# A change to a kernel

A Trainium2 kernel in raw Bass. Each change is traced through the code before it is run; then its result is given, and at the end why.

## The inputs

From the reference program:

~~~python
kernel_name = 'mk_gnn_preln_d2_gnn_r8_1206c7'
~~~

The reference program's inputs, by name, type and shape:

~~~text
x: float32 [12500, 256]
src: int32 [200000]
dst: int32 [200000]
edge_attr_16: float32 [200000, 16]
edge_attr_4: float32 [200000, 4]
L0_gnn_W_up0: float32 [64, 64]
L0_gnn_W_up1: float32 [64, 64]
L0_gnn_M1: float32 [16, 64]
L0_gnn_M2: float32 [64, 64]
L0_gnn_M3: float32 [64, 64]
L0_gnn_M4: float32 [64, 256]
L0_gnn_W_lin0: float32 [64, 64]
L0_gnn_W_lin1: float32 [64, 64]
L0_gnn_Wsc0: float32 [64, 64]
L0_gnn_Wsc1: float32 [64, 64]
L0_gnn_Wc0: float32 [64, 5]
L0_gnn_Wc1: float32 [64, 4]
L0_gnn_WB0: float32 [64, 64]
L0_gnn_WB1: float32 [64, 64]
L0_gnn_gamma0: float32 [64]
L0_gnn_beta0: float32 [64]
L0_gnn_gamma1: float32 [64]
L1_gnn_W1: float32 [256, 256]
L1_gnn_al1: float32 [4, 64]
L1_gnn_ar1: float32 [4, 64]
L1_gnn_b1: float32 [256]
L1_gnn_W2: float32 [256, 256]
L1_gnn_al2: float32 [4, 64]
L1_gnn_ar2: float32 [4, 64]
L1_gnn_b2: float32 [256]
~~~

## The kernel

This version passes the check below. Parts that the changes do not touch are left out, as marked.

~~~python
from contextlib import ExitStack
import numpy as np
import concourse.bass as bass
from concourse import mybir
F32, I32, BF16 = mybir.dt.float32, mybir.dt.int32, mybir.dt.bfloat16
ALU, ACT = mybir.AluOpType, mybir.ActivationFunctionType
X = mybir.AxisListType.X
P = 128
N, E, C, H, HID, R = 12500, 200000, 64, 4, 64, 16
D = 4 * C
NT = -(-N // P)
NP_ = NT * P
# ... lines 13 to 15 left out
HALF = 4 * P
SBT = 32
SB = -(-E // (SBT * P))
T = SB * SBT
EP = T * P
TG = 14
TP = T // TG
CH = EP // P
GR = D + 2 * H
FR = D + H
SPARE = 4
# ... lines 27 to 30 left out
class Signal:
    def __init__(self, sem, per=1, inc=1, ahead=0):
        self.sem, self.per, self.inc, self.base = sem, per, inc, ahead * per * inc
    def at(self, i, k=None, back=0):
        k = (self.per if k is None else k) - back * self.per
        return i * (self.per * self.inc) + (self.base + k * self.inc)
class Count:
    def __init__(self, sem):
        self.sem, self.n = sem, 0
    def up(self, ins):
        ins.then_inc(self.sem, 1)
        self.n += 1
        return self.n
def bc(ap, dim, shape):
    return ap.unsqueeze(dim).to_broadcast(shape)
def col(ap, n):
    return bass.IndirectOffsetOnAxis(ap=ap[:, n:n + 1], axis=0)
# ... lines 48 to 53 left out
def program(nc, a, out):
    q = Shared()
    q.a, q.out, q.sems = a, out, []
    top = ExitStack()
    with top:
# ... lines 59 to 62 left out
        def sb(ctx, name, shape, dt=F32):
            return ctx.enter_context(nc.sbuf_tensor(unique(name), shape, dt))
        def pb(ctx, name, shape, dt=F32):
            return ctx.enter_context(nc.psum_tensor(unique(name), shape, dt))
        def sem(name):
            q.sems.append(nc.alloc_semaphore(name=unique(name)))
            return q.sems[-1]
        def dram(name, shape, dt=F32):
            return nc.dram_tensor(name, shape, dt, kind="Internal").ap()
        q.sb, q.pb, q.sem = sb, pb, sem
        q.table0 = dram("table0", (NP_, D))
        q.table1 = dram("table1", (NP_, FR))
        q.hT_d = dram("hT_d", (P, 2, NP_))
        q.oT_d = dram("oT_d", (NQUAD, P, 4, 2 * P))
        q.x1_d = dram("x1_d", (NP_, D))
        q.er_d = dram("er_d", (NP_, H))
        q.sums0_x = dram("sums0", (8 * P + EP, D))
        q.sums0 = q.sums0_x[8 * P:, :]
        q.spare = 8 * P * D
        q.sums1 = dram("sums1", (EP, GR))
# ... lines 83 to 88 stand in the diff
        q.lastpos = sb(top, "lastpos", [P, T])
        q.whole = sb(top, "whole", [P, T])
        q.start_f = sb(top, "start_f", [P, SB, P], BF16)
        q.start_b = sb(top, "start_b", [P, SB, P], BF16)
# ... lines 93 to 98 left out
        q.cut_f = sb(top, "cut_f", [P, P])
        q.upto = sb(top, "upto", [P, P])
        q.row_idx = sb(top, "row_idx", [P, P], I32)
        q.first_idx = sb(top, "first_idx", [P, P], I32)
# ... lines 103 to 108 stand in the diff
        layer0_edges(nc, q)
        cleared(nc, q)
        stitch(nc, q, q.sums0, D, "s0")
        layer0_update(nc, q)
# ... lines 113 to 120 left out
def structure(nc, q):
    a, sb, pb = q.a, q.sb, q.pb
    line = a["dst_line"]
    with ExitStack() as c:
        ii = sb(c, "ii", [P, P], I32)
        d, dp, dn = (sb(c, n, [TP, TG, P], I32) for n in ("d", "dp", "dn"))
        same, pos, lp = (sb(c, n, [TP, TG, P]) for n in ("same", "pos", "lp"))
# ... lines 128 to 130 left out
        hi, lo = (sb(c, n, [TP, TG]) for n in ("hi", "lo"))
        oh = sb(c, "oh", [TP, 2, TG, P], BF16)
        cnt, cum, zero = (sb(c, n, [P, P]) for n in ("cnt", "cum", "zero"))
        m = [sb(c, f"m{k}", [P, SB, P], I32) for k in range(2)]
# ... lines 135 to 143 stand in the diff
        own = Count(q.sem("st_pool"))
        made = {}
        lay = [(src, dst, g0) for src, dst in ((lp, q.lastpos), (same, q.whole)) for g0 in range(0, TG, 4)]
        flat = lambda x: x[:, :, :].rearrange("p g e -> p (g e)")[:, ::-1]
        with nc.Block() as block:
            @block.gpsimd
            def _(eng):
                eng.iota(ii[:, :], pattern=[[1, P]], base=0, channel_multiplier=0).then_inc(s_io, 1)
                n = own.up(eng.memset(q.ident[:, :], 0.0))
                eng.wait_ge(own.sem, n)
# ... lines 154 to 156 left out
                eng.wait_ge(own.sem, n)
                eng.affine_select(out=q.upper[:, :], in_=q.upper[:, :], compare_op=ALU.is_gt, fill=0.0, base=0,
                                  pattern=[[1, P]], channel_multiplier=-1).then_inc(s_up, 1)
                eng.iota(fi_i[:, :], pattern=[[TP * P, TG]], base=0, channel_multiplier=P).then_inc(s_fi, 1)
                eng.iota(q.node_id[:, :], pattern=[[P, P]], base=0, channel_multiplier=1).then_inc(s_nid, 1)
                eng.wait_ge(s_nid, 1)
            @block.vector
            def _(eng):
# ... lines 165 to 186 left out
                    made["oh"] = dv.up(eng.tensor_tensor(oh[:, j, :, :], bc(v[:, :], 2, [TP, TG, P]),
                                                         bc(q.iota_f[:TP, :], 1, [TP, TG, P]), ALU.is_equal))
# ... lines 189 to 191 left out
                made["lp"] = n = dv.up(eng.tensor_tensor_scan(flat(lp), flat(same), flat(pos), 0.0, ALU.mult, ALU.add))
# ... lines 193 to 208 left out
                eng.wait_ge(dv.sem, f)
                eng.tensor_copy(q.fix_idx[:, :], fi[:, :])
                made["whole"] = dv.up(eng.tensor_copy(same[:, :, :], bc(wh[:, :], 2, [TP, TG, P])))
# ... lines 212 to 217 stand in the diff
                    eng.wait_ge(s_lp, x + 1)
                    made["lay"].append(dv.up(eng.tensor_copy(
                        dst[:, g0 * TP:g1 * TP].rearrange("p (g t) -> p g t", t=TP), ps[x % 2][:, 0:g1 - g0, 0:TP])))
                eng.wait_ge(s_c, 32)
                eng.tensor_tensor(q.samep[:, :], c0[:, :], c1[:, :], ALU.is_equal)
                eng.tensor_copy(q.chunk_node[:, :], c0[:, 0:1])
                for x, mask in enumerate((q.start_f, q.start_b)):
                    if x == 0:
                        eng.wait_ge(s_m0, 64)
                    eng.wait_ge(s_m1, 64 * (x + 1))
# ... lines 228 to 234 left out
            def _(eng):
                view = lambda o: line[o:o + EP].rearrange("(g p e) -> p g e", p=TP, e=P)
                for x, o in ((dp, 0), (d, 1), (dn, 2)):
                    eng.dma_start(x[:, :, :], view(o)).then_inc(s_d, 16)
                for x, o in ((c0, 1), (c1, 0)):
                    eng.dma_start(x[:, :], line[o:o + EP].rearrange("(p e) -> p e", p=P)).then_inc(s_c, 16)
                mview = lambda o: line[o:o + EP].rearrange("(s t e) -> t s e", t=SBT, e=P)
                for h in range(H):
                    eng.dma_start(m[0][h * SBT:(h + 1) * SBT, :, :], mview(1)).then_inc(s_m0, 16)
                for h in range(H):
                    eng.dma_start(m[1][h * SBT:(h + 1) * SBT, :, :], mview(0)).then_inc(s_m1, 16)
                eng.wait_ge(dv.sem, made["z"])
                eng.dma_start(q.er_start.rearrange("(p e) h -> p (e h)", p=P), z[:, :]).then_inc(s_z, 16)
# ... lines 248 to 253 stand in the diff
                eng.wait_ge(dv.sem, made["oh"])
                for g in range(TG):
                    ins = eng.matmul(hist[:, :], oh[:, 0, g, :], oh[:, 1, g, :], start=g == 0, stop=g == TG - 1)
                ins.then_inc(s_hist, 1)
                eng.wait_ge(s_up, 1)
                eng.wait_ge(dv.sem, made["cum"])
                eng.matmul(pre[:, :], q.upper[:, :], cum[:, P - 1:P], start=True, stop=True).then_inc(s_pre, 1)
                eng.wait_ge(s_id, 1)
                eng.wait_ge(dv.sem, made["cut"])
                eng.transpose(hist[:, :], cum[:, :], q.ident[:, :]).then_inc(s_cumT, 1)
                for x, (src, dst, g0) in enumerate(lay):
                    eng.wait_ge(dv.sem, max(made["lp"] if src is lp else made["whole"], made["lay"][x - 2] if x > 1 else 0))
# ... lines 266 to 268 left out
def layer0_nodes(nc, q):
    a, sb, pb = q.a, q.sb, q.pb
    B = 3
    with ExitStack() as c:
# ... lines 273 to 279 left out
        up = [sb(c, f"up{b}", [P, 2, D]) for b in range(B)]
        pT = [pb(c, f"pT{b}", [P, 2, 2 * P]) for b in range(2)]
        pU = [pb(c, f"pU{b}", [P, 2, D]) for b in range(2)]
        s_wz, s_w = q.sem("n0_wz"), q.sem("n0_w")
        s_x, s_tab, s_hts = ([q.sem(f"n0_{n}{b}") for b in range(B)] for n in ("x", "tab", "hts"))
        s_end = [q.sem(f"n0_end{b}") for b in range(2)]
        s_mv, s_rs, s_z, s_le, s_pT, s_h, s_pU, s_up = (q.sem("n0_" + n) for n in ("mv", "rs", "z", "le", "pT", "h", "pU", "up"))
        dv = Count(q.sem("n0_dv"))
        xin = a["x"].rearrange("(i k p) d -> i p k d", k=2, p=P)
        table = q.table0.rearrange("(i k p) d -> i p k d", k=2, p=P)
        with nc.Block() as block:
# ... lines 291 to 314 left out
            def _(eng):
                for i in range(NPAIR):
                    if i > 1:
                        eng.wait_ge(s_le, i - 1)
                    for k in range(2):
                        eng.indirect_dma_start(out=ends[i % 2][:, k, :], out_offset=None, in_=a["dst_rows"],
                                               in_offset=col(q.cut_idx, 2 * i + k)).then_inc(s_end[i % 2], 16)
# ... lines 322 to 398 left out
def node_edges(nc, q):
    sb, pb = q.sb, q.pb
# ... lines 401 to 405 left out
        dv = Count(q.sem("ne_dv"))
# ... lines 407 to 427 left out
            def _(eng):
                eng.wait_ge(s_cut, 1)
                eng.transpose(tr[:, 0, :], cut[:, :], q.ident[:, :]).then_inc(s_cutT, 1)
                eng.wait_ge(s_made, 1)
                for k, x in enumerate((cum, beg, non)):
                    eng.transpose(tr[:, k, :], x[:, :], q.ident[:, :]).then_inc(s_T, 1)
            @block.sync
            def _(eng):
                eng.wait_ge(s_cum, 1)
                eng.dma_start(line(1), cum[:, :]).then_inc(s_out, 16)
                eng.dma_start(q.behind_d[0:1], non[0, 0:1]).then_inc(s_out, 16)
                eng.wait_ge(s_out, 32)
                eng.dma_start(beg[:, :], line(0)).then_inc(s_in, 16)
# ... lines 441 to 675 stand in the diff
    base, skip = (sums, 0) if gat else (q.sums0_x, q.spare)
    CK = T // 4
    with ExitStack() as c:
# ... lines 679 to 690 left out
        s_fac, s_exp, s_al, s_ff, s_dm, s_sum = (q.sem(f"{name}_{n}") for n in ("fac", "exp", "al", "ff", "dm", "sum"))
        s_out, s_fin = (q.sem(f"{name}_{n}") for n in ("out", "fin"))
        dv = Count(q.sem(f"{name}_dv"))
        made = {"used": [], "dme": [], "fu": [], "ou": []}
# ... lines 695 to 699 left out
        with nc.Block() as block:
            @block.sync
            def _(eng):
                eng.dma_start(tl[:, :, :], sums.rearrange("(g p e) c -> p g e c", p=TP, e=P)[:, :, P - 1, :]).then_inc(s_tl, 16)
            @block.vector
            def _(eng):
                made["cb"] = dv.up(eng.memset(cb[:, :, 0:1], 0.0))
                if gat:
# ... lines 708 to 711 left out
                    for x, gs in enumerate([g for g in fours for _ in range(2)]):
                        eng.wait_ge(s_dm, x + 1)
                        dst = (mT, dT)[x % 2]
# ... lines 715 to 815 left out
                def _(eng):
                    for k, x in enumerate((al, gm)):
                        eng.wait_ge(s_fac, k + 1)
                        eng.activation(x[:, :], x[:, :], ACT.Exp).then_inc(s_exp, 1)
                    for k, x in enumerate((hd, cp)):
                        eng.wait_ge(s_al, k + 1)
                        eng.activation(x[:, :, D + H:GR], x[:, :, D + H:GR], ACT.Exp).then_inc(s_exp, 1)
# ... lines 823 to 834 left out
def layer0_update(nc, q):
    a, sb, pb = q.a, q.sb, q.pb
    RB = 3
# ... lines 838 to 855 left out
        s_wz, s_w, s_sw, s_stat = (q.sem("up_" + n) for n in ("wz", "w", "sw", "stat"))
        s_row, s_hs = ([q.sem(f"up_{n}{b}") for b in range(RB)] for n in ("row", "hs"))
        s_st = [q.sem(f"up_st{b}") for b in range(2)]
        s_m, s_pG, s_gT, s_pA, s_sq, s_B, s_pO, s_o, s_bn, s_rt = (q.sem("up_" + n) for n in ("m", "pG", "gT", "pA", "sq", "B", "pO", "o", "bn", "rt"))
        dv = Count(q.sem("up_dv"))
        half = lambda k: slice(k * C, (k + 1) * C)
# ... lines 862 to 877 left out
                def load(g):
                    w = width(g)
                    for k in range(2):
                        n0 = 4 * g * P + k * w
                        for h in range(2):
                            eng.dma_start(hs[g % RB][half(k), h::2, 0:w], q.hT_d[half(h), :, n0:n0 + w]).then_inc(s_hs[g % RB], 16)
# ... lines 884 to 898 left out
            def _(eng):
                for g in range(NQUAD):
                    if g >= RB:
                        eng.wait_ge(s_pG, g - RB + 1)
                    for x, t in enumerate(tiles_of(g)):
                        eng.indirect_dma_start(out=rows[g % RB][:, x, :], out_offset=None, in_=q.sums0_x, element_offset=q.spare,
                                               in_offset=col(q.row_idx, t)).then_inc(s_row[g % RB], 16)
# ... lines 906 to 1049 left out
    a, sb, pb = q.a, q.sb, q.pb
    B = 3
# ... lines 1052 to 1063 left out
        s_w, s_we = q.sem("n1_w"), q.sem("n1_we")
        s_in, s_x1 = ([q.sem(f"n1_{n}{b}") for b in range(B)] for n in ("in", "x1"))
        s_tab, s_sc = ([q.sem(f"n1_{n}{b}") for b in range(2)] for n in ("tab", "sc"))
        s_n, s_pN, s_mv, s_rs, s_z, s_pZ, s_h, s_pF, s_f = (q.sem("n1_" + n) for n in ("n", "pN", "mv", "rs", "z", "pZ", "h", "pF", "f"))
        dv = Count(q.sem("n1_dv"))
# ... lines 1069 to 1075 left out
                def load(g):
                    w = size(g) // 2 * P
                    eng.dma_start(oT[g % B][:, :, 0:w], q.oT_d[g, :, :, 0:w]).then_inc(s_in[g % B], 16)
                    eng.dma_start(x[g % B][:, 0:size(g), :], nodes(a["x"], g)).then_inc(s_in[g % B], 16)
# ... lines 1080 to 1103 left out
            def _(eng):
                for g in range(NQUAD):
                    eng.wait_ge(s_f, g + 1)
                    for i, t in enumerate(tiles_of(g)):
                        eng.indirect_dma_start(out=q.er_start, out_offset=col(q.first_idx, t), in_=f[g % 2][:, i, FR:GR],
                                               in_offset=None, bounds_check=EP - 1, oob_is_err=False).then_inc(s_sc[g % 2], 16)
                for b in range(2):
                    eng.wait_ge(s_sc[b], scattered(NQUAD - 1 - (NQUAD - 1 - b) % 2))
# ... lines 1112 to 1161 left out
                def features(g):
                    eng.wait_ge(s_h, g + 1)
                    if g > 0:
                        eng.wait_ge(s_f, g)
                    for i in range(size(g)):
                        for j in range(2):
                            ins = eng.matmul(pF[:, i, 0:GR], hT[g % 2][:, j, i * P:(i + 1) * P], we[:, j, :], start=j == 0, stop=j == 1)
                    ins.then_inc(s_pF, 1)
# ... lines 1170 to 1210 left out
    a, sb, pb = q.a, q.sb, q.pb
    B = 3
    with ExitStack() as c:
        bias = sb(c, "bias", [P, D])
# ... lines 1215 to 1221 left out
        dv = Count(q.sem(f"o{n}_dv"))
# ... lines 1223 to 1237 left out
            s_x1, s_out = ([q.sem(f"o{n}_{y}{b}") for b in range(B)] for y in ("x1", "out"))
# ... lines 1239 to 1371 left out
                    def features(g):
                        eng.wait_ge(s_h, g + 1)
                        if g > 0:
                            eng.wait_ge(s_f, g)
                        for i in range(size(g)):
                            for j in range(2):
                                ins = eng.matmul(pF[:, i, 0:GR], hT[g % 2][:, j, i * P:(i + 1) * P], we[:, j, :], start=j == 0, stop=j == 1)
                        ins.then_inc(s_pF, 1)
# ... lines 1380 to 1386 left out
    sb = q.sb
# ... lines 1388 to 1393 left out
            def _(eng):
                eng.indirect_dma_start(out=ini[:, :], out_offset=None, in_=q.er_d, in_offset=col(q.chunk_node, 0)).then_inc(s_ini, 16)
            @block.sync
            def _(eng):
                eng.dma_start(ch[:, :, :].rearrange("p e h -> p (e h)"), q.er_start.rearrange("(p e) h -> p (e h)", p=P)).then_inc(s_ch, 16)
                for h in range(H):
                    eng.wait_ge(s_held, h + 1)
                    eng.dma_start(q.er_edge.rearrange("h (p e) -> h p e", p=P)[h, :, :], held[:, h, :]).then_inc(s_out, 16)
                eng.wait_ge(s_out, 16 * H)
            @block.vector
            def _(eng):
                eng.wait_ge(s_ini, 16)
                eng.wait_ge(s_ch, 16)
                for h in range(H):
                    eng.tensor_tensor_scan(held[:, h, :], q.samep[:, :], ch[:, :, h], ini[:, h:h + 1], ALU.mult, ALU.add).then_inc(s_held, 1)
def gat_edges(nc, q, n):
    a, sb, pb = q.a, q.sb, q.pb
    NQ = SBT // 4
    with ExitStack() as c:
        er = sb(c, f"er_g{n}", [P, SB, P])
        ix = sb(c, f"ix_g{n}", [P, 2, SBT], I32)
        gb = sb(c, f"gb_g{n}", [P, 2, SBT, FR])
# ... lines 1416 to 1418 left out
        sel = sb(c, f"sel_g{n}", [P, 2, 4, P])
        ost = sb(c, f"ost_g{n}", [P, 2, 4, GR])
        pE = pb(c, f"pE{n}", [P, P])
        pW = pb(c, f"pW{n}", [P, 2, P])
        po = [pb(c, f"po{k}_{n}", [P, 2, 512]) for k in range(2)]
        nm = lambda x: f"{x}_g{n}"
        s_er = q.sem(nm("er"))
        s_ix = [Signal(q.sem(nm(f"ix{p}")), inc=16) for p in range(2)]
        s_g = [Signal(q.sem(nm(f"g{p}")), per=SBT, inc=16) for p in range(2)]
        s_elc = Signal(q.sem(nm("elc")))
        s_elT = Signal(q.sem(nm("elT")))
        s_d = Signal(q.sem(nm("d")))
        s_w = Signal(q.sem(nm("w")))
        s_wT = Signal(q.sem(nm("wT")))
        s_we = Signal(q.sem(nm("we")))
        s_msg = Signal(q.sem(nm("msg")), per=NQ)
        s_sum = Signal(q.sem(nm("sum")), per=2 * NQ, ahead=2)
        s_ev = Signal(q.sem(nm("ev")), per=2 * NQ, ahead=1)
        s_st = [Signal(q.sem(nm(f"st{p}")), per=NQ // 2, inc=16, ahead=1) for p in range(2)]
        dv = Signal(q.sem(nm("dv")), per=6)
        out_v = q.sums1.rearrange("(b j p) c -> b p j c", j=4, p=P)
        def over(eng, body, first=None):
            if first:
                first()
            with eng.Fori(0, SB // 2) as i:
                for p in range(2):
                    body(i * 2 + p, i, p, False)
            body(SB - 1, SB // 2, 0, True)
        assert SB % 2 == 1
        PREP = (NQ - 2, NQ - 1)
        with nc.Block() as block:
# ... lines 1450 to 1512 left out
            def _(eng):
# ... lines 1514 to 1527 left out
                def body(s, i, p, last):
# ... lines 1529 to 1540 left out
            def _(eng):
# ... lines 1542 to 1558 left out
                def body(s, i, p, last):
                    eng.wait_ge(s_we.sem, s_we.at(s))
                    for k in range(1, NQ + 1):
# ... lines 1562 to 1566 left out
                        eng.tensor_tensor(f, f, bc(gb[:, p, tl, D:FR], 3, [P, 4, H, C]), ALU.mult).then_inc(s_msg.sem, 1)
# ... lines 1568 to 1570 left out
def kernel(**inputs):
# ... lines 1572 to 1577 left out
    src, dst = _np.asarray(inputs["src"]), _np.asarray(inputs["dst"])
# ... lines 1579 to 1581 left out
    rbf = _np.concatenate([_np.asarray(inputs["edge_attr_16"]), _np.zeros((pad + SPARE * 1024, R), _np.float32)])
    sh = _np.concatenate([_np.asarray(inputs["edge_attr_4"]), _np.zeros((pad + SPARE * 1024, 4), _np.float32)])
    arrays = {
        "x": _np.concatenate([x, _np.zeros((NP_ - N, D), x.dtype)]),
# ... lines 1586 to 1592 stand in the diff
        if k[:2] in ("L0", "L1"):
            arrays[k] = _np.asarray(v)
    arrays["L1_gnn_W1"] = by_plane(arrays["L1_gnn_W1"].T).T
# ... lines 1596 to 1602 left out
~~~

## The check

Each version is built for the chip and then run in the instruction-level simulator with its race detector on. The run must end, and the outputs must be finite and agree with the reference within bounds. A version can fail by a data race, a semaphore race, a deadlock, NaN or inf, wrong values, a read of memory that it has not written, or a refusal by the build. The simulator fills memory that was never written with NaN and refuses most reads of bytes that still belong to an earlier tile. The race detector takes semaphore waits and drains, with what follows from them, as order. Queue order serves between TensorE's matmuls and transposes, except in the row-tile case below; on another engine it does not order a compute instruction's write after an earlier compute instruction's read, whatever the distance. It also counts as data races, when nothing orders them, two engines on one PSUM bank and 32-partition quadrant, reads included; two matmuls from different row tiles of one tiling mode into one bank and quadrant; and two Pool instructions in which different Q7 cores both read or both write the same 16 partitions, the cores being counted from each operand's start partition. A wait on an engine's compute instruction covers its earlier compute instructions. Most reads of SBUF or PSUM bytes last written under another tensor's name are refused, padding included.

## Change 1, to the kernel above

~~~diff
--- before.py
+++ after.py
@@ -83,6 +83,7 @@
         q.er_start = dram("er_start", (EP, H))
         q.behind_d = dram("behind", (1 + P * P,))
         q.er_edge = dram("er_edge", (H, EP))
+        q.pos_d = dram("pos_d", (5, EP + SPARE * 8 * P), BF16)
         q.iota_f = sb(top, "iota_f", [P, P])
         q.ident = sb(top, "ident", [P, P])
         q.upper = sb(top, "upper", [P, P])
@@ -103,6 +104,7 @@
         q.some = sb(top, "some", [P, P])
         q.eps_c = sb(top, "eps_c", [P, 1])
         q.stat = sb(top, "stat", [P, 4])
+        q.steps = sb(top, "steps", [5, P], BF16)
         structure(nc, q)
         layer0_nodes(nc, q)
         node_edges(nc, q)
@@ -135,9 +137,14 @@
         eq = sb(c, "eq", [P, SB, P], BF16)
         c0, c1 = (sb(c, n, [P, CH], I32) for n in ("c0", "c1"))
         z = sb(c, "z", [P, CH * H])
+        mp, one = (sb(c, n, [TP, TG, P], BF16) for n in ("mp", "one"))
+        prow = (oh[:, 0, :, :], oh[:, 1, :, :], mp[:, :, :], one[:, :, :], one[:, :, :])
+        n2, nl = (sb(c, n, [1, P], I32) for n in ("n2", "nl"))
+        nrow = sb(c, "nrow", [1, 5, P], BF16)
         ps = [pb(c, f"ps_s{k}", [P, 4, P]) for k in range(2)]
+        sq_i, sl_i = dn, dp
         hist, pre = pb(c, "hist", [P, P]), pb(c, "pre", [P, 1])
-        s_d, s_m0, s_m1, s_c, s_z = (q.sem("st_" + n) for n in ("d", "m0", "m1", "c", "z"))
+        s_d, s_m0, s_m1, s_c, s_z, s_pos = (q.sem("st_" + n) for n in ("d", "m0", "m1", "c", "z", "pos"))
         s_io, s_id, s_up, s_fi, s_nid = (q.sem("st_" + n) for n in ("io", "id", "up", "fi", "nid"))
         s_hist, s_pre, s_cumT, s_lp = (q.sem("st_" + n) for n in ("hist", "pre", "cumT", "lp"))
         dv = Count(q.sem("st_dv"))
@@ -212,6 +219,22 @@
                 eng.wait_ge(s_cumT, 1)
                 eng.tensor_copy(q.cut_f[:, :], hist[:, :])
                 eng.tensor_copy(q.cut_idx[:, :], hist[:, :])
+                k = dv.up(eng.tensor_tensor(sq_i[:, :, :], lp[:, :, :], lp[:, :, :], ALU.mult))
+                f = dv.up(eng.tensor_tensor(n2[:, :], q.iota_f[0:1, :], q.iota_f[0:1, :], ALU.mult))
+                eng.memset(prow[3], 1.0)
+                eng.memset(nrow[:, 0:2, :], 1.0)
+                eng.tensor_scalar(prow[2], lp[:, :, :], -2.0, None, ALU.mult)
+                eng.tensor_copy(nrow[:, 2, :], q.iota_f[0:1, :])
+                eng.wait_ge(dv.sem, k)
+                k = dv.up(eng.tensor_scalar(sl_i[:, :, :], sq_i[:, :, :], 127, None, ALU.bitwise_and))
+                eng.wait_ge(dv.sem, f)
+                f = dv.up(eng.tensor_scalar(nl[:, :], n2[:, :], 127, None, ALU.bitwise_and))
+                eng.wait_ge(dv.sem, k)
+                eng.tensor_copy(prow[1], sl_i[:, :, :])
+                made["prow"] = dv.up(eng.tensor_tensor(prow[0], sq_i[:, :, :], sl_i[:, :, :], ALU.subtract))
+                eng.wait_ge(dv.sem, f)
+                eng.tensor_copy(nrow[:, 4, :], nl[:, :])
+                made["nrow"] = dv.up(eng.tensor_tensor(nrow[:, 3, :], n2[:, :], nl[:, :], ALU.subtract))
                 made["lay"] = []
                 for x, (src, dst, g0) in enumerate(lay):
                     g1 = min(g0 + 4, TG)
@@ -248,6 +271,13 @@
                 eng.wait_ge(dv.sem, made["m1"])
                 for h in range(H):
                     eng.dma_start(m[1][h * SBT:(h + 1) * SBT, :, :], mview(2)).then_inc(s_m1, 16)
+                eng.wait_ge(dv.sem, made["prow"])
+                for r in range(5):
+                    eng.dma_start(q.pos_d[r, 0:EP].rearrange("(g p e) -> p g e", p=TP, e=P), prow[r]).then_inc(s_pos, 16)
+                    eng.dma_start(q.pos_d[r, EP:].rearrange("(p e) -> p e", e=P), one[0:SPARE * 8, 0, :]).then_inc(s_pos, 16)
+                eng.wait_ge(dv.sem, made["nrow"])
+                eng.dma_start(q.steps[:, :], nrow[0:1, :, :]).then_inc(s_pos, 16)
+                eng.wait_ge(s_pos, 176)
                 eng.wait_ge(s_z, 16)
             @block.tensor
             def _(eng):
@@ -441,235 +471,277 @@
 def layer0_edges(nc, q):
     a, sb, pb = q.a, q.sb, q.pb
     B = 4
+    K = 2 * B
     with ExitStack() as c:
-        m1 = sb(c, "m1", [2 * R, 2 * HID])
-        m23 = sb(c, "m23", [2 * HID, 2, 2 * HID])
+        m1 = sb(c, "m1", [4 * R, 2 * HID])
+        m23 = sb(c, "m23", [2 * HID, 2, HID])
         m4 = sb(c, "m4", [2 * HID, D])
-        at = sb(c, "at", [2 * R, B, HALF])
+        at = sb(c, "at", [4 * R, 2, HALF])
         sh = sb(c, "sh", [P, B, 8, 4])
         ix = sb(c, "ix", [P, B, 8], I32)
+        pos = sb(c, "pos", [5, 2, SBT // 2, P], BF16)
         gb = sb(c, "gb", [P, B, 8, 4, C])
-        r = sb(c, "r", [P, 2, HALF])
-        r3 = sb(c, "r3", [P, 2, HALF])
-        t02 = sb(c, "t02", [P, 2, 4, 2, C])
-        sel = sb(c, "sel", [P, 2, 4, P])
+        r = [sb(c, f"r{n}", [P, 2, HALF]) for n in range(2)]
+        r3 = sb(c, "r3", [P, 2, 2, HALF])
+        sel = sb(c, "sel", [P, 4, 4, P])
         msg = sb(c, "msg", [P, 2, 4, 4, C])
-        dots = sb(c, "dots", [P, 4, 4, 3, C])
-        tmp = sb(c, "tmp", [P, 4, 3, C])
+        tmp = sb(c, "tmp", [P, 2, 4, 4, C])
+        dots = sb(c, "dots", [P, 4, 3, C])
         qd = sb(c, "qd", [P, 4, C])
-        p1 = sb(c, "p1", [P, 4, C])
         ost = sb(c, "ost", [P, 2, 4, D])
-        pm = [pb(c, f"pm{k}", [P, HALF]) for k in range(2)]
+        pm = pb(c, "pm", [P, 2, HALF])
         pt = [pb(c, f"pt{k}", [P, 4, D]) for k in range(2)]
         po = pb(c, "po", [P, 4, D])
         s_wz, s_w, s_m4 = (q.sem("l0_" + n) for n in ("wz", "w", "m4"))
-        s_at = [Signal(q.sem(f"at{g}"), inc=16) for g in range(B)]
-        s_at[0].base = 16
+        s_at = [Signal(q.sem(f"at{m}"), inc=16, ahead=1 - m) for m in range(2)]
+        s_pos = [Signal(q.sem(f"pos{m}"), inc=16) for m in range(2)]
         s_sh = [Signal(q.sem(f"sh{g}"), inc=16) for g in range(B)]
         s_ix = [Signal(q.sem(f"ix{g}"), inc=16) for g in range(B)]
         s_g = [Signal(q.sem(f"g{g}"), per=8, inc=16) for g in range(B)]
-        s_dot = Signal(q.sem("dot"), per=2 * B)
-        s_mm = Signal(q.sem("mm"), per=3 * B)
-        s_si = Signal(q.sem("si"), per=3 * B)
+        s_mm = Signal(q.sem("mm"), per=6)
+        s_si = Signal(q.sem("si"), per=6)
         s_mm.base = s_si.base = 3
-        s_t = Signal(q.sem("t"), per=2 * B)
-        s_ts = Signal(q.sem("ts"), per=2 * B)
-        s_msg = Signal(q.sem("msg"), per=2 * B, ahead=1)
-        s_sum = Signal(q.sem("sum"), per=2 * B, ahead=1)
-        s_ev = Signal(q.sem("ev"), per=2 * B, ahead=1)
+        s_pt = Signal(q.sem("pt"), per=K)
+        s_ts = Signal(q.sem("ts"), per=K)
+        s_dd = Signal(q.sem("dd"), per=K)
+        s_sel = Signal(q.sem("sel"), per=K, ahead=1)
+        s_msg = Signal(q.sem("msg"), per=K, ahead=1)
+        s_sum = Signal(q.sem("sum"), per=K, ahead=1)
+        s_ev = Signal(q.sem("ev"), per=K, ahead=1)
         s_st = [Signal(q.sem(f"st{k}"), per=B, inc=16, ahead=1) for k in range(2)]
-        dv = Signal(q.sem("dv"), per=2 * B * 7)
-        s1_of = lambda g, ts: bc(sh[:, g, ts, 1:4], 3, [P, 4, 3, C])
+        dv = Signal(q.sem("dv"), per=K * 8, ahead=1)
         out_v = q.sums0_x.rearrange("(b j p) c -> b p j c", j=4, p=P)
+        pos_v = q.pos_d.rearrange("r (s t e) -> r s t e", t=SBT // 2, e=P)
+        hid = lambda h: slice(h * HID, (h + 1) * HID)
+        group = lambda k: ((k - 1) // 2) % B
+        pair = lambda k: ((k - 1) // 4) % 2
+        def over(eng, body):
+            with eng.Fori(0, SB - 1) as i:
+                body(i, False)
+            body(SB - 1, True)
         with nc.Block() as block:
             @block.sync
             def _(eng):
                 for s in s_st:
                     eng.sem_inc(s.sem, s.base)
-                def load(i, g):
+                def features(i, m):
+                    eng.dma_start(at[:, m, :], a["rbf"][i * 2 + m, :, :]).then_inc(s_at[m].sem, 16)
+                def positions(i, m):
+                    eng.dma_start(pos[:, m, :, :], pos_v[:, i * 2 + m, :, :]).then_inc(s_pos[m].sem, 16)
+                def edges(i, g):
                     eng.dma_start(ix[:, g, :], a["src_cols"][i * B + g, :, :]).then_inc(s_ix[g].sem, 16)
-                    eng.dma_start(at[:, g, :], a["rbf"][i * B + g, :, :]).then_inc(s_at[g].sem, 16)
                     eng.dma_start(sh[:, g, :, :].rearrange("p t k -> p (t k)"), a["sh"][i * B + g, :, :]).then_inc(s_sh[g].sem, 16)
-                def store(i, k):
-                    eng.wait_ge(s_ev.sem, s_ev.at(i, k))
-                    eng.nop(nofuse=True)
-                    eng.dma_start(out_v[i * (2 * B) + (k - 1), :, :, :], ost[:, k % 2, :, :]).then_inc(s_st[k % 2].sem, 16)
+                def body(i, last):
+                    for k in range(1, K + 1):
+                        eng.wait_ge(s_ev.sem, s_ev.at(i, k - 1))
+                        eng.nop(nofuse=True)
+                        eng.dma_start(out_v[i * K + k, :, :, :], ost[:, (k - 1) % 2, :, :]).then_inc(s_st[(k - 1) % 2].sem, 16)
+                        if k == 4:
+                            eng.wait_ge(s_mm.sem, s_mm.at(i, 1))
+                            eng.nop(nofuse=True)
+                            features(i + 1, 1)
+                        if k == 8 and not last:
+                            eng.wait_ge(s_mm.sem, s_mm.at(i, 4))
+                            eng.nop(nofuse=True)
+                            features(i + 2, 0)
+                        if k % 2 == 0 and not last:
+                            eng.wait_ge(s_msg.sem, s_msg.at(i, k))
+                            eng.nop(nofuse=True)
+                            edges(i + 1, group(k))
+                            if k in (4, 8):
+                                eng.wait_ge(s_sel.sem, s_sel.at(i, k))
+                                eng.nop(nofuse=True)
+                                positions(i + 1, pair(k))
                 for g in range(B):
-                    load(0, g)
+                    edges(0, g)
+                for m in range(2):
+                    features(0, m)
+                    positions(0, m)
                 eng.wait_ge(s_wz, 1)
                 for h in range(2):
-                    here = slice(h * HID, (h + 1) * HID)
-                    eng.dma_start(m1[h * R:(h + 1) * R, here], a["L0_gnn_M1"]).then_inc(s_w, 16)
-                    eng.dma_start(m4[here, :], a["L0_gnn_M4"]).then_inc(s_w, 16)
+                    for g in range(2):
+                        eng.dma_start(m1[(2 * g + h) * R:(2 * g + h + 1) * R, hid(h)], a["L0_gnn_M1"]).then_inc(s_w, 16)
+                    eng.dma_start(m4[hid(h), :], a["L0_gnn_M4"]).then_inc(s_w, 16)
                     for n in range(2):
-                        eng.dma_start(m23[here, n, here], a[f"L0_gnn_M{n + 2}"]).then_inc(s_w, 16)
-                with eng.Fori(0, SB) as i:
+                        eng.dma_start(m23[hid(h), n, :], a[f"L0_gnn_M{n + 2}"]).then_inc(s_w, 16)
+                eng.wait_ge(s_mm.sem, 1)
+                features(1, 0)
+                over(eng, body)
+                eng.wait_ge(s_ev.sem, s_ev.at(SB - 1, K))
+                eng.dma_start(out_v[SB * K + 1, :, :, :], ost[:, K % 2, :, :]).then_inc(s_st[K % 2].sem, 16)
+                eng.wait_ge(s_st[0].sem, s_st[0].at(SB - 1) + 16)
+                eng.wait_ge(s_st[1].sem, s_st[1].at(SB - 1))
+                for m in range(2):
+                    eng.wait_ge(s_at[m].sem, 16 * (SB + 1))
+            @block.gpsimd
+            def _(eng):
+                def body(i, last):
                     for g in range(B):
-                        store(i, 2 * g + 1)
-                        store(i, 2 * g + 2)
-                        eng.wait_ge(s_msg.sem, s_msg.at(i, 2 * g + 2))
+                        eng.wait_ge(s_ix[g].sem, s_ix[g].at(i))
+                        eng.wait_ge(s_msg.sem, s_msg.at(i, 2 * g + 2, back=1))
                         eng.nop(nofuse=True)
-                        load(i + 1, g)
-                for k in (1, 2):
-                    store(SB - 1, 2 * B + k)
-                    eng.wait_ge(s_st[k % 2].sem, s_st[k % 2].at(SB - 1, B + 1))
-                for g in range(B):
-                    for s in (s_ix[g], s_sh[g]):
-                        eng.wait_ge(s.sem, s.at(SB))
-                    eng.wait_ge(s_at[g].sem, 16 * (SB + 1))
-            @block.gpsimd
-            def _(eng):
-                def gathers(i, g):
-                    eng.wait_ge(s_ix[g].sem, s_ix[g].at(i))
-                    eng.wait_ge(s_msg.sem, s_msg.at(i, 2 * g + 2, back=1))
-                    eng.nop(nofuse=True)
-                    for j in range(8):
-                        eng.indirect_dma_start(out=gb[:, g, j, :, :].rearrange("p a c -> p (a c)"), out_offset=None,
-                                               in_=q.table0[:, :],
-                                               in_offset=bass.IndirectOffsetOnAxis(ap=ix[:, g, j:j + 1], axis=0)).then_inc(s_g[g].sem, 16)
-                def products(i, g):
-                    eng.wait_ge(s_g[g].sem, s_g[g].at(i))
-                    eng.wait_ge(s_sh[g].sem, s_sh[g].at(i))
-                    for k in (2 * g + 1, 2 * g + 2):
-                        ts = slice(4 * ((k - 1) % 2), 4 * ((k - 1) % 2) + 4)
-                        eng.wait_ge(s_msg.sem, s_msg.at(i, k - 4))
-                        eng.nop(nofuse=True)
-                        eng.tensor_tensor(dots[:, k % 4, :, :, :], gb[:, g, ts, 1:4, :], s1_of(g, ts), ALU.mult).then_inc(s_dot.sem, 1)
-                with eng.Fori(0, SB) as i:
-                    gathers(i, 0)
-                    for g in range(1, B):
-                        gathers(i, g)
-                        products(i, g - 1)
-                    products(i, B - 1)
+                        for j in range(8):
+                            eng.indirect_dma_start(out=gb[:, g, j, :, :].rearrange("p a c -> p (a c)"), out_offset=None,
+                                                   in_=q.table0[:, :],
+                                                   in_offset=bass.IndirectOffsetOnAxis(ap=ix[:, g, j:j + 1], axis=0)).then_inc(s_g[g].sem, 16)
+                over(eng, body)
             @block.tensor
             def _(eng):
-                eng.sem_inc(s_sum.sem, s_sum.base)
-                def mlp(n, g, parity):
-                    lhsT, rhs = ((m1[:, :], at[:, g, :]), (m23[:, 0, :], r[:, 0, :]), (m23[:, 1, :], r[:, 1, :]))[n]
-                    eng.matmul(pm[parity][:, :], lhsT, rhs, start=True, stop=True).then_inc(s_mm.sem, 1)
-                def paths(g, half):
+                eng.sem_inc(s_sum.sem, s_sum.base - 1)
+                def first_layer(m):
+                    for g in range(2):
+                        ins = eng.matmul(pm[:, g, :], m1[2 * R * g:2 * R * (g + 1), :], at[2 * R * g:2 * R * (g + 1), m, :], start=True, stop=True)
+                    ins.then_inc(s_mm.sem, 1)
+                def next_layer(n):
+                    for x, y in ((0, 0), (1, 1), (0, 1), (1, 0)):
+                        ins = eng.matmul(pm[hid(y), x, :], m23[hid(x), n, :], r[n][hid(x), y, :], start=True, stop=True)
+                    ins.then_inc(s_mm.sem, 1)
+                def paths(k):
+                    for j in range(2):
+                        for h in range(2):
+                            j0 = (2 * ((k - 1) % 2) + j) * P
+                            ins = eng.matmul(pt[k % 2][:, 2 * h + j, :], r3[hid(h), pair(k), group(k) % 2, j0:j0 + P], m4[hid(h), :], start=True, stop=True)
+                    ins.then_inc(s_pt.sem, 1)
+                def distances(k):
                     for j in range(4):
-                        h0 = HID * half
-                        ins = eng.matmul(pt[half][:, j, :], r3[h0:h0 + HID, g % 2, j * P:(j + 1) * P],
-                                         m4[h0:h0 + HID, :], start=True, stop=True)
-                    ins.then_inc(s_t.sem, 1)
+                        ins = eng.matmul(pm[:, 0, j * P:(j + 1) * P], pos[:, pair(k), 4 * ((k - 1) % 4) + j, :], q.steps[:, :], start=True, stop=True)
+                    ins.then_inc(s_dd.sem, 1)
                 def sums(i, k):
-                    eng.wait_ge(s_msg.sem, s_msg.at(i, k - 2))
+                    eng.wait_ge(s_msg.sem, s_msg.at(i, k))
+                    eng.wait_ge(s_sel.sem, s_sel.at(i, k))
                     eng.wait_ge(s_ev.sem, s_ev.at(i, k - 1))
                     for j in range(4):
-                        ins = eng.matmul(po[:, j, :], sel[:, k % 2, j, :], msg[:, k % 2, j, :, :].rearrange("p a c -> p (a c)"),
-                                         start=True, stop=True)
+                        eng.matmul(po[:, j, :], sel[:, k % 4, j, :], msg[:, k % 2, j, :, :].rearrange("p a c -> p (a c)"), start=True, stop=False)
+                        ins = eng.matmul(po[:, j, 2 * C:D], sel[:, k % 4, j, :], tmp[:, k % 2, j, 2:4, :].rearrange("p a c -> p (a c)"), start=False, stop=True)
                     ins.then_inc(s_sum.sem, 1)
                 eng.wait_ge(s_m4, 1)
                 eng.wait_ge(s_at[0].sem, 16)
-                for n in range(3):
-                    if n:
-                        eng.wait_ge(s_si.sem, n)
-                    mlp(n, 0, n % 2 == 0)
-                with eng.Fori(0, SB) as i:
-                    for g in range(B):
-                        x = 3 * g
-                        eng.wait_ge(s_at[(g + 1) % B].sem, s_at[(g + 1) % B].at(i))
-                        eng.wait_ge(s_si.sem, s_si.at(i, x))
-                        mlp(0, (g + 1) % B, x % 2)
-                        eng.wait_ge(s_msg.sem, s_msg.at(i, 2 * g - 1))
-                        paths(g, 0)
-                        eng.wait_ge(s_si.sem, s_si.at(i, x + 1))
-                        mlp(1, (g + 1) % B, (x + 1) % 2)
-                        sums(i, 2 * g + 1)
-                        eng.wait_ge(s_msg.sem, s_msg.at(i, 2 * g))
-                        paths(g, 1)
-                        eng.wait_ge(s_si.sem, s_si.at(i, x + 2))
-                        mlp(2, (g + 1) % B, x % 2)
-                        sums(i, 2 * g + 2)
-                for k in (1, 2):
-                    sums(SB - 1, 2 * B + k)
+                first_layer(0)
+                for n in range(2):
+                    eng.wait_ge(s_si.sem, n + 1)
+                    next_layer(n)
+                eng.wait_ge(s_si.sem, 3)
+                eng.wait_ge(s_pos[0].sem, 16)
+                paths(1)
+                distances(1)
+                def body(i, last):
+                    for k in range(1, K + 1):
+                        x = k if k < 5 else k - 1
+                        if not (last and k == K):
+                            eng.wait_ge(s_msg.sem, s_msg.at(i, k - 1))
+                            if k == 4:
+                                eng.wait_ge(s_pos[1].sem, s_pos[1].at(i))
+                                eng.wait_ge(s_si.sem, s_si.at(i, 3))
+                            if k == 8:
+                                eng.wait_ge(s_pos[0].sem, s_pos[0].at(i + 1))
+                                eng.wait_ge(s_si.sem, s_si.at(i, 6))
+                            paths(k + 1)
+                            eng.wait_ge(s_sel.sem, s_sel.at(i, k))
+                            if k not in (1, 5) and not (last and k > 5):
+                                eng.wait_ge(s_si.sem, s_si.at(i, x - 1))
+                            distances(k + 1)
+                        sums(i, k - 1)
+                        if k in (1, 5):
+                            if not (last and k == 5):
+                                m = 1 - pair(k)
+                                eng.wait_ge(s_at[m].sem, s_at[m].at(i, 1))
+                                eng.wait_ge(s_sel.sem, s_sel.at(i, k + 1))
+                                first_layer(m)
+                        elif k not in (4, 8) and not (last and k > 4):
+                            eng.wait_ge(s_si.sem, s_si.at(i, x - 1))
+                            eng.wait_ge(s_sel.sem, s_sel.at(i, k + 1))
+                            eng.nop(nofuse=True)
+                            next_layer((k - 2) % 4)
+                over(eng, body)
+                sums(SB - 1, K)
             @block.scalar
             def _(eng):
-                eng.sem_inc(s_ev.sem, s_ev.base)
-                def silu(n, g, parity):
-                    dst = (r[:, 0, :], r[:, 1, :], r3[:, g % 2, :])[n]
-                    eng.activation(dst, pm[parity][:, :], ACT.Silu).then_inc(s_si.sem, 1)
-                def scaled(i, g, half):
-                    k = 2 * g + 1 + half
-                    eng.wait_ge(s_t.sem, s_t.at(i, k))
-                    eng.wait_ge(s_msg.sem, s_msg.at(i, k - 2))
+                eng.sem_inc(s_ev.sem, s_ev.base - 1)
+                eng.sem_inc(s_sel.sem, s_sel.base)
+                def silu(n, m):
+                    dst = (r[0][:, :, :], r[1][:, :, :], r3[:, m, :, :])[n]
+                    eng.activation(dst, pm[:, :, :], ACT.Silu).then_inc(s_si.sem, 1)
+                def scaled(i, k):
+                    eng.wait_ge(s_pt.sem, s_pt.at(i, k))
                     for j in range(4):
-                        ins = eng.activation(t02[:, half, j, :, :],
-                                             pt[half][:, j, :].rearrange("p (a c) -> p a c", c=C)[:, 0:3:2, :],
-                                             ACT.Copy, scale=sh[:, g, 4 * half + j, 0:1])
+                        w = pt[k % 2][:, j, :].rearrange("p (a c) -> p a c", c=C)[:, 0:3:2, :]
+                        ins = eng.activation(w, w, ACT.Copy, scale=sh[:, group(k), 4 * ((k - 1) % 2) + j, 0:1])
                     ins.then_inc(s_ts.sem, 1)
+                def choose(i, k):
+                    eng.wait_ge(s_dd.sem, s_dd.at(i, k))
+                    eng.wait_ge(s_sum.sem, s_sum.at(i, k - 4))
+                    eng.activation(sel[:, k % 4, :, :], pm[:, 0, :].rearrange("p (j e) -> p j e", e=P), ACT.Relu, scale=-1.0, bias=1.0).then_inc(s_sel.sem, 1)
                 def evac(i, k):
                     eng.wait_ge(s_sum.sem, s_sum.at(i, k))
-                    eng.wait_ge(s_st[k % 2].sem, s_st[k % 2].at(i, (k + 1) // 2 - 1))
+                    eng.wait_ge(s_st[k % 2].sem, s_st[k % 2].at(i, (k + 2) // 2 - 1))
                     for j in (0, 2):
                         ins = eng.activation(ost[:, k % 2, j:j + 2, :], po[:, j:j + 2, :], ACT.Copy)
                     ins.then_inc(s_ev.sem, 1)
                 for n in range(3):
                     eng.wait_ge(s_mm.sem, n + 1)
-                    silu(n, 0, n % 2 == 0)
-                with eng.Fori(0, SB) as i:
-                    for g in range(B):
-                        x = 3 * g
-                        eng.wait_ge(s_mm.sem, s_mm.at(i, x + 1))
-                        silu(0, g + 1, x % 2)
-                        eng.wait_ge(s_sh[g].sem, s_sh[g].at(i))
-                        scaled(i, g, 0)
-                        eng.wait_ge(s_mm.sem, s_mm.at(i, x + 2))
-                        silu(1, g + 1, (x + 1) % 2)
-                        evac(i, 2 * g + 1)
-                        scaled(i, g, 1)
-                        eng.wait_ge(s_mm.sem, s_mm.at(i, x + 3))
-                        silu(2, g + 1, x % 2)
-                        evac(i, 2 * g + 2)
-                for k in (1, 2):
-                    evac(SB - 1, 2 * B + k)
+                    silu(n, 0)
+                eng.wait_ge(s_sh[0].sem, 16)
+                scaled(0, 1)
+                choose(0, 1)
+                def body(i, last):
+                    for k in range(1, K + 1):
+                        x = k if k < 5 else k - 1
+                        if not (last and k == K):
+                            if k % 2 == 0:
+                                eng.wait_ge(s_sh[group(k + 1)].sem, s_sh[group(k + 1)].at(i + k // K))
+                            scaled(i, k + 1)
+                            choose(i, k + 1)
+                        evac(i, k - 1)
+                        if k not in (4, 8) and not (last and k > 4):
+                            eng.wait_ge(s_mm.sem, s_mm.at(i, x))
+                            silu((k - 1) % 4, 1 - pair(k))
+                over(eng, body)
+                evac(SB - 1, K)
             @block.vector
             def _(eng):
-                eng.memset(m1[:, :], 0.0)
-                eng.memset(m23[:, :, :], 0.0).then_inc(s_wz, 1)
-                eng.wait_ge(s_w, 128)
+                eng.memset(m1[:, :], 0.0).then_inc(s_wz, 1)
+                eng.sem_inc(dv.sem, dv.base)
+                eng.wait_ge(s_w, 160)
                 eng.tensor_scalar(m4[:, 3 * C:D], m4[:, 3 * C:D], float(np.float32(1.0) / np.sqrt(np.float32(3.0))), None, ALU.mult).then_inc(s_m4, 1)
                 eng.memset(sel[:, :, :, :], 0.0)
+                eng.memset(tmp[:, :, :, :, :], 0.0)
                 eng.memset(msg[:, :, :, :, :], 0.0).then_inc(s_msg.sem, s_msg.base)
-                with eng.Fori(0, SB) as i:
+                def body(i, last):
                     n = 0
                     def own(ins):
                         nonlocal n
                         n += 1
                         ins.then_inc(dv.sem, 1)
                         return n
-                    for k in range(1, 2 * B + 1):
-                        g, half, b = (k - 1) // 2, (k - 1) % 2, k % 2
-                        ts = slice(4 * half, 4 * half + 4)
+                    for k in range(1, K + 1):
+                        g, b = group(k), k % 2
+                        ts = slice(4 * ((k - 1) % 2), 4 * ((k - 1) % 2) + 4)
                         x0 = gb[:, g, ts, 0, :]
                         x1 = gb[:, g, ts, 1:4, :]
-                        s1 = s1_of(g, ts)
-                        w = pt[half][:, :, :].rearrange("p t (a c) -> p t a c", c=C)
-                        eng.wait_ge(s_sum.sem, s_sum.at(i, k))
-                        eng.tensor_tensor(sel[:, b, :, :], bc(q.lastpos[:, bass.ds(i * SBT + 4 * (k - 1), 4)], 2, [P, 4, P]),
-                                          bc(q.iota_f[:, :], 1, [P, 4, P]), ALU.is_equal)
-                        if half == 0:
+                        s1 = bc(sh[:, g, ts, 1:4], 3, [P, 4, 3, C])
+                        w = pt[b][:, :, :].rearrange("p t (a c) -> p t a c", c=C)
+                        if k % 2 == 1:
                             eng.wait_ge(s_g[g].sem, s_g[g].at(i))
                             eng.wait_ge(s_sh[g].sem, s_sh[g].at(i))
-                        eng.wait_ge(s_msg.sem, s_msg.at(i, k - 1))
-                        eng.wait_ge(s_dot.sem, s_dot.at(i, k))
-                        k2 = own(eng.tensor_tensor(qd[:, :, :], dots[:, k % 4, :, 0, :], dots[:, k % 4, :, 1, :], ALU.add))
+                        eng.wait_ge(dv.sem, dv.at(i, n))
+                        k1 = own(eng.tensor_tensor(dots[:, :, :, :], x1, s1, ALU.mult))
+                        eng.wait_ge(s_ts.sem, s_ts.at(i, k))
+                        k2 = own(eng.tensor_tensor(w[:, :, 1, :], x0, w[:, :, 1, :], ALU.mult))
+                        eng.wait_ge(dv.sem, dv.at(i, k1))
+                        k3 = own(eng.tensor_tensor(qd[:, :, :], dots[:, :, 0, :], dots[:, :, 1, :], ALU.add))
+                        eng.wait_ge(s_sum.sem, s_sum.at(i, k - 2))
                         eng.wait_ge(dv.sem, dv.at(i, k2))
-                        k3 = own(eng.tensor_tensor(qd[:, :, :], qd[:, :, :], dots[:, k % 4, :, 2, :], ALU.add))
-                        eng.wait_ge(s_ts.sem, s_ts.at(i, k))
-                        k4 = own(eng.tensor_tensor(p1[:, :, :], x0, w[:, :, 1, :], ALU.mult))
+                        k4 = own(eng.tensor_tensor(msg[:, b, :, 1:4, :], bc(w[:, :, 1, :], 2, [P, 4, 3, C]), s1, ALU.mult))
                         eng.wait_ge(dv.sem, dv.at(i, k3))
-                        k5 = own(eng.tensor_tensor(qd[:, :, :], qd[:, :, :], w[:, :, 3, :], ALU.mult))
-                        eng.wait_ge(dv.sem, dv.at(i, k4))
-                        k6 = own(eng.tensor_tensor(msg[:, b, :, 1:4, :], bc(p1[:, :, :], 2, [P, 4, 3, C]), s1, ALU.mult))
-                        k7 = own(eng.tensor_tensor(tmp[:, :, :, :], x1, bc(t02[:, half, :, 1, :], 2, [P, 4, 3, C]), ALU.mult))
-                        k8 = own(eng.tensor_tensor(msg[:, b, :, 0, :], x0, t02[:, half, :, 0, :], ALU.mult))
-                        eng.wait_ge(dv.sem, dv.at(i, k7))
-                        eng.tensor_tensor(msg[:, b, :, 1:4, :], msg[:, b, :, 1:4, :], tmp[:, :, :, :], ALU.add)
+                        k5 = own(eng.tensor_tensor(qd[:, :, :], qd[:, :, :], dots[:, :, 2, :], ALU.add))
+                        k6 = own(eng.tensor_tensor(tmp[:, b, :, 1:4, :], x1, bc(w[:, :, 2, :], 2, [P, 4, 3, C]), ALU.mult))
+                        k7 = own(eng.tensor_tensor(tmp[:, b, :, 0, :], x0, w[:, :, 0, :], ALU.mult))
+                        eng.wait_ge(dv.sem, dv.at(i, k5))
+                        k8 = own(eng.tensor_tensor(msg[:, b, :, 0, :], qd[:, :, :], w[:, :, 3, :], ALU.mult))
                         eng.wait_ge(dv.sem, dv.at(i, k8))
-                        eng.tensor_tensor(msg[:, b, :, 0, :], msg[:, b, :, 0, :], qd[:, :, :], ALU.add).then_inc(s_msg.sem, 1)
+                        eng.tensor_tensor(msg[:, b, :, 0:2, :], msg[:, b, :, 0:2, :], tmp[:, b, :, 0:2, :], ALU.add).then_inc(s_msg.sem, 1)
                     assert n == dv.per
+                over(eng, body)
 def stitch(nc, q, sums, cw, name):
     sb, pb = q.sb, q.pb
     gat = cw > D
@@ -1586,7 +1658,7 @@
         "src_cols": srcp.reshape(EP // 1024 + SPARE, 8, P).transpose(0, 2, 1),
         "dst_rows": dstp.reshape(T, P),
         "dst_line": _np.concatenate([_np.full(1, -1, dst.dtype), dstp, _np.full(1, -2, dst.dtype)]),
-        "rbf": rbf.reshape(EP // 1024 + SPARE, 2, HALF, R).transpose(0, 1, 3, 2).reshape(-1, 2 * R, HALF),
+        "rbf": rbf.reshape(-1, 2, 2, 2, 2 * P, R).transpose(0, 1, 3, 5, 2, 4).reshape(-1, 4 * R, HALF),
         "sh": sh.reshape(EP // 1024 + SPARE, 8, P, 4).transpose(0, 2, 1, 3).reshape(-1, P, 32),
     }
     for k, v in inputs.items():
~~~

### Trace

1. Hunks in order.
 - `q.pos_d` (5, EP+4096) BF16 in DRAM.
 - `q.steps` [5, P] BF16 in SBUF.
 - `structure` gains `mp`, `one`, `n2`, `nl`, `nrow`; aliases `prow` on `oh` and `sq_i, sl_i = dn, dp`; adds `s_pos`.
 - `structure`'s vector stream writes `prow` and `nrow`; its sync stream stores eleven DMAs.
 - `layer0_edges` is rewritten: `pm` becomes one two-bank tensor, `sel` gets four slots and moves from vector to ScalarE, `r3`, `tmp` and `at` change shape, `pos` is added, and signals are renumbered.
 - The host `rbf` layout changes.

2. Constants: NT=98, SB=49, T=1568, EP=200704, TP=112, TG=14, K=8. `s_pos` gets 5·2+1 = 11 DMAs, 176, equal to the wait. The tail row is 4096 elements, and `one[0:32, 0, :]` gives 4096.

3. Does the distance come out exactly? The rows are hi(lp²), lo(lp²), -2lp, 1, 1 against 1, 1, n, hi(n²), lo(n²), so the sum is (lp-n)². Hi parts are multiples of 128 up to 126·128, low parts are at most 127, and -2lp is at most 254 in magnitude for positions 0..127; each fits bf16. `ACT.Relu, scale=-1.0, bias=1.0` then gives 1 on equality and 0 otherwise. The lines that make `pos` in `structure` are left out; the range rests on the old `is_equal` with `iota_f`.

4. Are the aliases in `structure` free? `oh` is read by the hist matmuls. The transpose with `s_cumT` is later on PE, and vector does `eng.wait_ge(s_cumT, 1)` before the new code, so those reads are ended. PE had waited for `made["cut"]`, which also covers earlier vector accesses; where `dn` and `dp` are read is left out. `made["prow"]` and `made["nrow"]` each follow every row they publish.

5. Space. Listed new tiles in `structure` add about 9.5 KiB, and the printed tiles there total about 162,160 bytes. With the persistent tiles the sum comes close to 208 KiB, but several allocations are left out, so no total can be formed. PSUM in `layer0_edges` is pm 2 + pt 4 + po 2 = 8 banks, all of them.

6. Host layout. `reshape(-1, 2, 2, 2, 256, 16)` with the transpose yields rows (group, pair h, R) and columns (half, 256). `m1[(2g+h)R, hid(h)]` puts (h, g) into `pm[hid(h), g]`. Each `next_layer` swaps the two, so after two layers `r3[hid(h), m, g]` holds the columns that `paths` reads with `j0 = (2*((k-1)%2)+j)*P`. Total 204800/2048 = 100 blocks; the largest index is 49·2+1 = 99. This agrees.

7. Row tiles. `next_layer` writes bank x from row tile x, `paths` writes bank h of `pt` from row tile h (2h+j is bank h, 2 KiB each), and `first_layer` writes bank g from row tile g. No two row tiles of one mode meet in a bank.

8. Feature counts. `s_at[1]` gets features 0..49, 50·16 = 800; `s_at[0]` gets 0, 1 and i+2 for i=0..47, also 50. The final waits ask 16·50. Increments of `s_mm` per trip: k=1,2,3,5,6,7, six, matching `per=6`. Weight DMAs: 4+2+4 = 10, 160, matching `s_w`. `m23` lost its memset, but all of `m23[hid(h), n, :]` is loaded.

9. Stores and gathers. `s_ev` starts at 7, and trip k stores `sums(k-1)` at block i·8+k, so the first real one lands at block 2 = 8·P rows, `q.spare`. Gathers wait for `s_msg` at 8i+2g+2, below the base 8 at i=0, and later after the last reader of `gb[:, g]`.

10. `sel` has a new writer. Who writes it before its first read? Vector does, in this order: `m4` scaled with `.then_inc(s_m4, 1)`, then `eng.memset(sel[:, :, :, :], 0.0)`, `eng.memset(tmp...)`, `eng.memset(msg...).then_inc(s_msg.sem, s_msg.base)`. ScalarE also does, in its prologue: `choose(0, 1)` writes `sel[:, 1, :, :]`.

11. Is the prologue `choose(0, 1)` behind the memset? Its waits:
 - `s_dd.at(0, 1)` = 1, from `distances(1)` on PE.
 - `s_sum.at(0, -3)` = 8-3 = 5, already met by PE's opening `sem_inc` of 7.
 - before it, `s_mm` 1..3, `s_sh[0]` ≥ 16 from DMA, and `s_pt` ≥ 1.
 PE's own prologue waits are `s_m4` ≥ 1, `s_at[0]` ≥ 16, `s_si` ≥ 1, 2, 3, and `s_pos[0]` ≥ 16. The only vector event in the chain is `s_m4`.

12. The `s_m4` increment comes from an instruction that stands before the `sel` memset, so it covers only what precedes it. The memset's first published completion is `s_msg` = 8, and the first waits for that are PE's `s_msg.at(0, 0)` in the body at k=1 and the sync and gpsimd waits; none precedes `choose(0, 1)` on ScalarE. The big architecture page of the Trainium skill says engines run their own instruction streams and synchronise only through semaphores.

13. So a vector write of all four `sel` slots and a ScalarE write of slot 1 touch the same bytes with no order. Could timing order them? The memset is probably earlier in time, after three MLP layers on PE, but the detector takes waits and drains as order, not time. In the old code vector wrote `sel` itself, behind its wait on `s_sum`, and no other engine wrote it; the removed `is_equal` took that wait, and the ordering, with it.

14. Later `choose` calls: `choose(0, 2)` waits on `distances(2)`, behind PE's `s_msg.at(0, 0)` = 8, hence behind the memset. Only the prologue call is bare. The remaining vector chain (`dots`, `qd`, `tmp`, `msg`) has waits k1, k2, k3, k5, k8, and the `s_sum.at(i, k - 2)` wait guards both `msg` and `tmp` slots.

15. `pm` bank 0 between distances and the MLP: `distances(k+1)` waits for `s_sel.at(i, k)` and the preceding `s_si`; `first_layer` and `next_layer` wait for `s_sel.at(i, k + 1)`. These close. `paths(k+1)` waits for `s_msg.at(i, k - 1)`, which ends vector's use of the same `pt`.

16. Weighing: the unordered `sel` writes occur on every schedule, in the first moments of `layer0_edges`. A build refusal over SBUF space in `structure`, or over the [5, P] against [1, 5, P] DMA shapes, would come earlier but is not shown by the printed lines. The forecast is a data race between the vector memset of `sel` and ScalarE's first `choose`.

Verdict before the run: it fails with a data race (chance of passing: 12 in 100).

### Result

The version failed with a data race.

~~~text
RaceCondition: Single-core race (core 0)
WRITE(sel_1) without proper synchronization with prior op WRITE(sel_1) which is DVE instruction #513, but this WRITE is only synchronized with DVE instructions through #512.
Prior Instruction I-4183 : DVE Memset out=[dt.float32@sel_1_set:[[2048, 128], [1, 2048]]] mode=Const constant=0 
Current Instruction I-3892 : ACT Activation wait:S[sum_1]>=5 out=[dt.float32@sel_1_set+512:[[2048, 128], [1, 512]]] in=[dt.float32@pm_1_set:[[1024, 128], [1, 512]], 1, -1, 0] func=ActivationFunctionType.Relu  update:S[sel_2]++1
~~~

## Trying a fix

Steps 10 to 13 found it: prior write #513 is the `sel` memset, #512 the `m4` scale that carries `s_m4`, and the current write is `choose(0, 1)` on slot 1, offset 512. Memsetting `sel` before #512 puts it under `s_m4`, which PE passes on through `s_dd`.

~~~diff
--- before.py
+++ after.py
@@ -703,6 +703,6 @@
                 eng.sem_inc(dv.sem, dv.base)
                 eng.wait_ge(s_w, 160)
+                eng.memset(sel[:, :, :, :], 0.0)
                 eng.tensor_scalar(m4[:, 3 * C:D], m4[:, 3 * C:D], float(np.float32(1.0) / np.sqrt(np.float32(3.0))), None, ALU.mult).then_inc(s_m4, 1)
-                eng.memset(sel[:, :, :, :], 0.0)
                 eng.memset(tmp[:, :, :, :, :], 0.0)
                 eng.memset(msg[:, :, :, :, :], 0.0).then_inc(s_msg.sem, s_msg.base)
~~~

A wait on the `m4` scale now covers the memset: PE waits for `s_m4` before `distances(1)`, and ScalarE waits for `s_dd` before `choose(0, 1)`. Slot 0 is still zero for `sums(0, 0)`. No count, tile or wait changes, so no deadlock is added. The recounted `pm`, `pt`, `ost` and store signals close. What remains is a second fault behind the early stop, in values or in left-out code. Chance of passing: 85 in 100.

The patched version passed the check.

The check found no second fault behind the first; the patched version was not run on a chip. The patch cures the race, since the selections of slot 1 can no longer be zeroed late. It gives up one overlap: PE's prologue, which starts behind `s_m4`, now also waits for the whole `sel` memset. The `tmp` and `msg` memsets need no such move, as vector alone writes those tiles, behind its waits on `dv`, and PE reads them behind `s_msg`.

## Why change 1 failed

The deciding rule is a skill page's: engines synchronise only through semaphores, and a completion signal says nothing of what its engine runs next.

Before the change the same memset stood in the same place, also behind `s_m4`. It was harmless there, because `is_equal` filled `sel` behind its wait on `s_sum`, and PE raised that to the awaited count only after it had read `sel` behind `s_msg`.

The hazard is real on a chip: a late memset would zero the selections of slot 1. Whether the timing ever allows it is not run; three Silu passes stand between.

The trace in hindsight. The forecast was right, by the reported cause. Steps 10 to 13 decided it.

Step 9 is false in "below the base 8 at i=0": 2g+2 gives 2, 4, 6 and 8, so g=3 equals the base; the memset's increment still meets it.

Step 15 is false in "`distances(k+1)` waits for `s_sel.at(i, k)` and the preceding `s_si`": the `s_si` wait is skipped at k = 1 and 5, where an earlier wait already covers the last Silu, and after k = 5 in the last trip, which has no later Silu.

Step 5's "about 9.5 KiB" is a slip: `mp`, `one`, `n2`, `nl` and `nrow` come to 9,472 bytes, which is 9.25 KiB. Its total of 162,160 bytes already counts them so.

Steps 3, 4 and 5 rested partly on left-out lines. The failing run got past the build, which settles step 16's doubts about space and the `q.steps` DMA shapes. The patched version's pass settles step 3's values for this input.

To carry over. When the writer of a buffer moves to another engine, check that every initialising write left on the old engine is ordered before the new writer's first write to the same bytes, by its own wait or through another engine's waits, prologue calls included; a signal on an instruction before the memset does not cover it.
